# A change to a kernel

A Trainium2 kernel in raw Bass. Each change is traced through the code before it is run; then its result is given, and at the end why.

## The inputs

The reference program's inputs, by name, type and shape:

~~~text
x: float32 [16, 512, 128]
adj: float32 [512, 512]
L0_gnn_alpha_train: float32 [512]
L0_gnn_w: float32 [128, 128]
L0_gnn_d: float32 [128]
L0_gnn_fc_in_w: float32 [128, 128]
L0_gnn_fc_in_b: float32 [128]
L1_gnn_W_lin: float32 [128, 128]
L1_gnn_W_val: float32 [128, 128]
L1_gnn_a: float32 [4, 32]
L1_gnn_W_out: float32 [128, 128]
L1_gnn_src: int32 [256]
L1_gnn_dst: int32 [256]
~~~

## The kernel

This version passes the check below. Parts that the changes do not touch are left out, as marked.

~~~python
from contextlib import ExitStack
from math import comb
import concourse.bass as bass
from concourse import mybir
ALU = mybir.AluOpType
ACT = mybir.ActivationFunctionType
AX_X = mybir.AxisListType.X
F32 = mybir.dt.float32
F32R = mybir.dt.float32r
BF16 = mybir.dt.bfloat16
I32 = mybir.dt.int32
U32 = mybir.dt.uint32
P = 128
STEPS = 8
DT = 1.0 / STEPS
POW = 3
LN_EPS = 1e-5
LOG_EPS = 1e-8
SLOPE = 0.2
FAR = -1e30
LEAST = -3e38
def gnn_two_layers(nc, x, adj, alpha, w, d, fc_w, fc_b, W_lin, W_val, a, W_out, src, dst, out):
    B, N, D = x.shape
    E = src.shape[0]
    HEADS, DH = a.shape
    NT = N // P
    ET = E // P
    GB = 4
    NG = B // GB
    W = GB * D
    GH = GB * HEADS
    BLOCKS = (STEPS + POW) // POW
    assert D == P and N == NT * P and E == 2 * P and NT == 4 and BLOCKS == 3 and W == 512
    with ExitStack() as ctx:
        def sb(name, shape, dt=F32, where=ctx):
            return where.enter_context(nc.sbuf_tensor(name, shape, dt))
        def sem(name):
            return ctx.enter_context(nc.semaphore(name))
        X = sb("X", [P, NG, GB, NT, D])
        MT = [sb(f"MT{j}_{k}", [P, NT, N], F32R) for j in (1, 2, 3) for k in ("hi", "lo")]
        M1h, M1l, M2h, M2l, M3h, M3l = MT
        Zh = sb("Zh", [P, POW, BLOCKS * D], F32R)
        Zl = sb("Zl", [P, POW, BLOCKS * D], F32R)
        TB = sb("TB", [P, NT, D])
        gat = sb("gat", [P, NT, 2 * E], F32R)
        scat = sb("scat", [P, ET, N], F32R)
# ... lines 47 to 50 left out
        apad = sb("apad", [P, GB, GH])
        lgrow = sb("lgrow", [GH, E])
        far = sb("far", [GH, E + 1], BF16)
        same = sb("same", [GH, E + 1], BF16)
        mean1 = sb("mean1", [P, NG * GB * NT])
        rstd1 = sb("rstd1", [P, NG * GB * NT])
        stats = sb("stats", [P, GB * NT, 6])
        lnw = sb("lnw", [P, 6, GB * NT])
# ... lines 59 to 67 left out
        selr = sb("selr", [GH, GB, P], F32R)
        atth = sb("atth", [GH, E], F32R)
        attl = sb("attl", [GH, E], F32R)
        sm = [sb(f"sm{i}", [GH, E]) for i in range(3)]
        with ExitStack() as before:
            lr = sb("lr", [P, 2 * E], F32, before)
            lrt = sb("lrt", [P, 2 * E], F32, before)
        avh = sb("avh", [P, 2, E], F32R)
        avl = sb("avl", [P, 2, E], F32R)
        with ExitStack() as early:
            A = sb("A", [P, NT, N], F32, early)
# ... lines 79 to 101 left out
        B1 = sb("B1", [P, NT, W])
        Ch = sb("Ch", [P, NT, W], F32R)
        Cl = sb("Cl", [P, NT, W], F32R)
        Gh = sb("Gh", [P, 2, 2 * E], F32R)
        Gl = sb("Gl", [P, 2, 2 * E], F32R)
# ... lines 107 to 114 left out
        norm2 = sb("norm2", [P, 2, GB * NT])
# ... lines 116 to 128 left out
        bank = [ctx.enter_context(nc.psum_tensor(f"bank{i}", [P, 512], F32)) for i in range(8)]
        PV, PZ, PA, PL = bank[0:2], bank[2:4], bank[4:6], bank[6:8]
        VB = PV + PA[1:2]
# ... lines 132 to 139 left out
            """.split()
        S = type("Semaphores", (), {n: sem(n) for n in names})
        ld_adj = [sem(f"ld_adj{h}") for h in range(2)]
        x_loaded = [sem(f"x_loaded{g}") for g in range(NG)]
        x_d = x.rearrange("(g b) (p t) d -> g p b t d", b=GB, t=NT)
        out_d = out.rearrange("(g b) (p t) d -> g p b t d", b=GB, t=NT)
        def xg(g, b=None, t=None):
            v = X[:, bass.ds(g, 1), :, :, :]
            if t is None:
                return v[:, :, b, :, :].rearrange("p o t d -> p (o t) d")
            if b is None:
                return v[:, :, :, t, :].rearrange("p o b d -> p (o b) d")
            return v[:, :, b, t, :].rearrange("p o d -> p (o d)")
        def ht(t):
            return (lrt if t % 2 else lr)[:, :]
        def gather_bank(b, last):
            return (PL + PV if last else PL + PL)[b][:, :]
        def gathered(p, last):
            if last:
                return B2h[:, 2 * p:2 * p + 2, :], B2l[:, 2 * p:2 * p + 2, :]
            return Gh[:, :, :], Gl[:, :, :]
        def weighted(p):
            return (Gh[:, 0, :], Gl[:, 0, :]) if p else (
                avh[:, :, :].rearrange("p b e -> p (b e)"), avl[:, :, :].rearrange("p b e -> p (b e)"))
        def leaked(p, last):
            return B1[:, 0, :] if last and p else lr[:, :]
        def sloped(p, last):
            return B1[:, 1, :] if last and p else lrt[:, :]
        def project_banks(p, last):
            return PV if last and p else PL
        def part(t):
            return slice(t * P, (t + 1) * P)
        block = ctx.enter_context(nc.Block())
        @block.sync
        def _(sp):
            for t in range(0, NT, 2):
                sp.dma_start(A[:, t:t + 2, :], adj.rearrange("(p t) m -> p t m", t=NT)[:, t:t + 2, :]).then_inc(ld_adj[t // 2], 16)
            sp.wait_ge(S.ld_alpha, 16)
            sp.dma_start(X[:, 0, :, :, :], x_d[0]).then_inc(x_loaded[0], 16)
            for i, m in enumerate((W_lin, W_val, W_out)):
                sp.dma_start(wraw[:, 1 + i, :], m).then_inc(S.ld_l1, 16)
            sp.dma_start(small[:, 5:6], a.rearrange("h (e o) -> (h e) o", o=1)).then_inc(S.ld_a, 16)
            for g in range(1, NG):
                sp.dma_start(X[:, g, :, :, :], x_d[g]).then_inc(x_loaded[g], 16)
            for i, e in enumerate((src, dst)):
                sp.dma_start(irow[:, i, :], e.partition_broadcast(P)).then_inc(S.ld_idx, 16)
                sp.dma_start(icol[:, i, :], e.rearrange("(p t) -> p t", t=ET)).then_inc(S.ld_idx, 16)
            with sp.Fori(0, NG - 1) as g:
                sp.wait_ge(S.s_out, g * NT + NT)
                sp.dma_start(out_d[bass.ds(g, 1)].rearrange("o p b t d -> (o p) b t d"),
                             X[:, bass.ds(g, 1), :, :, :].rearrange("p o b t d -> p (o b) t d")).then_inc(S.stored, 16)
            for t in range(NT):
                sp.wait_ge(S.s_out, (NG - 1) * NT + t + 1)
                sp.dma_start(out_d[NG - 1][:, :, t, :], X[:, NG - 1, :, t, :]).then_inc(S.stored, 16)
            sp.wait_ge(S.stored, 16 * (NG - 1 + NT))
        @block.gpsimd
        def _(pool):
            exact = dict(allow_small_or_imprecise_dtypes=True)
# ... lines 198 to 230 left out
            def body(g, last):
                x0_norm(g, 2)
                x0_norm(g, 3)
                if not last:
                    x0_norm(g + 1, 0)
                add_bias(g)
                if not last:
                    x0_norm(g + 1, 1)
# ... lines 239 to 244 left out
        def _(pe):
            def product(o, ah, al, bh, bl, start, stop):
                pe.matmul(o, ah, bh, start=start, stop=False)
                pe.matmul(o, ah, bl, start=False, stop=False)
                return pe.matmul(o, al, bh, start=False, stop=stop)
# ... lines 250 to 381 left out
            def cube(g, t, stage):
# ... lines 383 to 394 left out
                for m in range(NT):
                    if t == 0 and stage == 1:
                        pe.wait_ge(S.z_lo, g * (GB * NT) + ((GB - 1) * NT + m + 1))
                    elif t == 0:
                        pe.wait_ge(S.c_lo, g * NT + (m + 1))
                    mm = product(PA[t % 2][:, :], M3h[:, m, part(t)], M3l[:, m, part(t)], bh[:, m, :], bl[:, m, :],
                                 m == 0, m == NT - 1)
                mm.then_inc(S.a1_mm if stage == 1 else S.a2_mm, 1)
            def gather(g, b, last=False):
                if b == 2 and not last:
                    pe.wait_ge(S.u_lr, g * 2 + 1)
                elif b == 3 and not last:
                    pe.wait_ge(S.q_cp, g * 2 + 1)
                o = gather_bank(b, last)
                for t in range(NT):
                    if b == 0:
                        pe.wait_ge(S.h_lo, g * NT + (t + 1))
                    pe.matmul(o, Ch[:, t, part(b)], gat[:, t, :], start=(t == 0), stop=False)
                    mm = pe.matmul(o, Cl[:, t, part(b)], gat[:, t, :], start=False, stop=(t == NT - 1))
                mm.then_inc(S.g_mm, 1)
            def project(g, p, last=False):
                pe.wait_ge(S.g_lo, g * GB + (2 * p + 2))
                gh, gl = gathered(p, last)
                ub, qb = project_banks(p, last)
                product(ub[:, :], linh[:, :], linl[:, :], gh[:, :, 0:E], gl[:, :, 0:E], True, True).then_inc(S.u_mm, 1)
                product(qb[:, :], valh[:, :], vall[:, :], gh[:, :, E:2 * E], gl[:, :, E:2 * E], True, True).then_inc(S.q_mm, 1)
            def scores(g, p, last=False):
                pe.wait_ge(S.u_lr, g * 2 + (p + 1))
                if p == 0:
                    pe.wait_ge(S.a2_out, g * NT + NT)
                for b in range(2 * p, 2 * p + 2):
                    mm = pe.matmul(PA[0][0:GH, 0:E], apad[:, b, :], leaked(p, last)[:, (b % 2) * E:(b % 2 + 1) * E],
                                   start=(b == 0), stop=(b == GB - 1))
                mm.then_inc(S.e_mm, 1)
            def spread(g, p, last=False):
                if p == 0:
                    pe.wait_ge(S.attn_ready, g + 1)
                if not last:
                    pe.wait_ge(S.z_lo, (g + 1) * (GB * NT) + (GB * NT - 1 + p))
                for b in range(2 * p, 2 * p + 2):
                    for m in (atth, attl):
                        mm = pe.matmul(PZ[p][:, (b % 2) * E:(b % 2 + 1) * E], selr[:, b, :], m[:, :],
                                       start=(m is atth), stop=(m is attl))
                mm.then_inc(S.bc_mm, 1)
            def project_out(g, p, last=False):
                pe.wait_ge(S.av_lo, g * 2 + (p + 1))
                if p == 0:
                    pe.wait_ge(S.u_lr, g * 2 + 2)
                    pe.wait_ge(S.q_cp, g * 2 + 2)
                vh, vl = weighted(p)
                for t in range(ET):
                    for b in range(2 * p, 2 * p + 2):
                        at = slice((b % 2) * E + t * P, (b % 2) * E + (t + 1) * P)
                        mm = product(PL[t][:, part(b)], vh[:, at], vl[:, at],
                                     outh[:, :], outl[:, :], True, True)
                mm.then_inc(S.y_mm, 1)
            def scatter(g, t):
                if t >= 2:
                    pe.wait_ge(S.s_out, g * NT + (t - 1))
                if t == 1:
                    pe.wait_ge(S.y_lo, g * ET + 2)
                for r in range(ET):
                    if t == 0:
                        pe.wait_ge(S.y_lo, g * ET + (r + 1))
                    pe.matmul(PL[t % 2][:, :], scat[:, r, part(t)], Gh[:, r, :], start=(r == 0), stop=False)
                    mm = pe.matmul(PL[t % 2][:, :], scat[:, r, part(t)], Gl[:, r, :], start=False, stop=(r == ET - 1))
                mm.then_inc(S.s_mm, 1)
            def first_body():
                powers(0, 0)
                powers(0, 1)
                setup_square(3, 0, NT - 1)
# ... lines 466 to 483 left out
            def body(g, last):
# ... lines 485 to 507 left out
                cube(g, 3, 1)
                project_out(l, 0)
                project_out(l, 1)
                for t in range(NT):
                    cube(g, t, 2)
                    if t and not last:
                        scatter(l, t - 1)
                for t in range(0 if last else NT - 1, NT):
                    scatter(l, t)
            setup_features()
            setup_transposes(2, NT)
            setup_square(2, 0, NT)
# ... lines 520 to 522 left out
                body(g, False)
            body(NG - 1, True)
            l = NG - 1
            for b in range(GB):
                gather(l, b, True)
            for p in range(2):
                project(l, p, True)
            for p in range(2):
                scores(l, p, True)
            for p in range(2):
                spread(l, p, True)
            for p in range(2):
                project_out(l, p, True)
            for t in range(NT):
                scatter(l, t)
        @block.scalar
        def _(act):
            def copy(o, i):
                return act.activation(o, i, ACT.Copy)
            def x0_round(g, b):
# ... lines 543 to 547 left out
            def powers(g, b, j0=0, j1=POW):
                n = g * GB + b
                for j in range(j0, j1):
                    act.wait_ge(S.v_mm, g * (GB * POW) + (b * POW + j + 1))
                    if j == 0 and not (type(g) is int and g == 0 and b < 2):
                        act.wait_ge(S.z_mm, n * NT - NT)
                    copy(Vh[:, b % 2, j, :], VB[j][:, :]).then_inc(S.v_hi, 1)
# ... lines 555 to 572 left out
            def second_std(g):
                act.wait_ge(S.ln2_var, g + 1)
                act.activation(lnw[:, 4, :], lnw[:, 3, :], ACT.Sqrt).then_inc(S.ln2_std, 1)
# ... lines 576 to 580 left out
            def gather(g, b, last=False):
                act.wait_ge(S.g_mm, g * GB + (b + 1))
                if b == 2 and not last:
                    act.wait_ge(S.q_mm, g * 2 + 1)
                copy(gathered(b // 2, last)[0][:, b % 2, :], gather_bank(b, last)).then_inc(S.g_hi, 1)
            def project(g, p, last=False):
                act.wait_ge(S.u_mm, g * 2 + (p + 1))
                ub, qb = project_banks(p, last)
                act.activation(sloped(p, last), ub[:, :], ACT.Copy, scale=SLOPE).then_inc(S.u_t, 1)
                act.wait_ge(S.q_mm, g * 2 + (p + 1))
                copy(vv[:, 2 * p:2 * p + 2, :].rearrange("p b e -> p (b e)"), qb[:, :]).then_inc(S.q_cp, 1)
            def exponent(g):
                act.wait_ge(S.e_shift, g + 1)
                act.activation(sm[2][:, :], sm[1][:, :], ACT.Exp).then_inc(S.e_exp, 1)
            def attention_round(g):
                act.wait_ge(S.att_full, g + 1)
                copy(atth[:, :], sm[1][:, :]).then_inc(S.att_hi, 1)
            def weigh(g, p, last=False):
                act.wait_ge(S.av_f, g * 2 + (p + 1))
                copy(weighted(p)[0],
                     vv[:, 2 * p:2 * p + 2, :].rearrange("p b e -> p (b e)")).then_inc(S.av_hi, 1)
            def edge_out(g, t):
                if t == 0:
                    act.wait_ge(S.y_mm, g * 2 + 2)
                copy(Gh[:, t, :], PL[t][:, :]).then_inc(S.y_hi, 1)
            def setup():
                act.dma_start(small[:, 0:NT], alpha.rearrange("(p t) -> p t", t=NT)).then_inc(S.ld_alpha, 16)
                act.dma_start(wraw[:, 0, :], w).then_inc(S.ld_w, 16)
                act.dma_start(small[:, 4:5], d.rearrange("(p o) -> p o", o=1)).then_inc(S.ld_cols, 16)
# ... lines 610 to 697 left out
            def body(g, last):
# ... lines 699 to 735 left out
                    x0_round(g + 1, 1)
                for t in range(ET):
                    edge_out(l, t)
                second_std(g)
            setup()
            first_body()
            with act.Fori(1, NG - 1) as g:
                body(g, False)
            body(NG - 1, True)
            l = NG - 1
            for t in range(NT):
                second_round(l, t)
            for b in range(GB):
                gather(l, b, True)
            for p in range(2):
                project(l, p, True)
            exponent(l)
            attention_round(l)
            for p in range(2):
                weigh(l, p, True)
            for t in range(ET):
                edge_out(l, t)
        @block.vector
        def _(dve):
            def tt(o, x_, y_, op):
                return dve.tensor_tensor(o, x_, y_, op)
            def ts(o, x_, s1, s2, op0, op1=None):
                return dve.tensor_scalar(o, x_, s1, s2, op0, op1) if op1 is not None else dve.tensor_scalar(o, x_, s1, s2, op0)
            def stt(o, x_, s, y_, op0, op1):
                return dve.scalar_tensor_tensor(out=o, in0=x_, scalar=s, in1=y_, op0=op0, op1=op1)
            def low(o, v, hi):
                return tt(o, v, hi.bitcast(F32), ALU.subtract)
            def norm_mean(count, step, var, mean_out):
                st = stats[:, :, :]
                me, ve, mo, vo = st[:, :, 1], st[:, :, 2], st[:, :, 4], st[:, :, 5]
                tt(lnw[:, 0, :], me, mo, ALU.add)
                tt(lnw[:, 1, :], me, mo, ALU.subtract)
                tt(lnw[:, 2, :], ve, vo, ALU.add).then_inc(step, 1)
                dve.wait_ge(step, count + 1)
                tt(lnw[:, 1, :], lnw[:, 1, :], lnw[:, 1, :], ALU.mult)
                ts(mean_out, lnw[:, 0, :], 0.5, None, ALU.mult).then_inc(step, 1)
                dve.wait_ge(step, count + 2)
                stt(lnw[:, 2, :], lnw[:, 1, :], D / 4.0, lnw[:, 2, :], ALU.mult, ALU.add).then_inc(step, 1)
                dve.wait_ge(step, count + 3)
                ts(lnw[:, 3, :], lnw[:, 2, :], 1.0 / D, LN_EPS, ALU.mult, ALU.add).then_inc(var, 1)
            def norm_rstd(g, count, step, std, rstd_out):
                dve.wait_ge(std, g + 1)
                dve.reciprocal(lnw[:, 5, :], lnw[:, 4, :]).then_inc(step, 1)
                dve.wait_ge(step, count + 4)
                tt(lnw[:, 0, :], lnw[:, 5, :], lnw[:, 5, :], ALU.mult).then_inc(step, 1)
                dve.wait_ge(step, count + 5)
                tt(lnw[:, 0, :], lnw[:, 0, :], lnw[:, 3, :], ALU.mult).then_inc(step, 1)
                dve.wait_ge(step, count + 6)
                ts(lnw[:, 0, :], lnw[:, 0, :], -0.5, 1.5, ALU.mult, ALU.add).then_inc(step, 1)
                dve.wait_ge(step, count + 7)
                tt(rstd_out, lnw[:, 5, :], lnw[:, 0, :], ALU.mult).then_inc(step, 1)
                dve.wait_ge(step, count + NORM_STEPS)
            NORM_STEPS = 8
            def first_stats(g, b):
# ... lines 795 to 816 left out
            def x0_low(g, b):
                dve.wait_ge(S.x0_hi, g * GB + (b + 1))
                stt(x0l[:, b % 2, :, :].rearrange("p t d -> p (t d)"), xt[:, :], 0.0,
                    x0h[:, b % 2, :, :].rearrange("p t d -> p (t d)").bitcast(F32), ALU.max, ALU.subtract).then_inc(S.x0_lo, 1)
            def powers(g, b, j0=0, j1=POW):
                for j in range(j0, j1):
                    dve.wait_ge(S.v_hi, g * (GB * POW) + (b * POW + j + 1))
                    low(Vl[:, b % 2, j, :], VB[j][:, :], Vh[:, b % 2, j, :]).then_inc(S.v_lo, 1)
# ... lines 825 to 835 left out
            def first_layer(g, t):
                dve.wait_ge(S.tb_added, g * NT + (t + 1))
                dve.wait_ge(S.a2_mm, g * NT + (t + 1))
                tt(xg(g, None, t), PA[t % 2][:, :].rearrange("p (b d) -> p b d", b=GB), xg(g, None, t), ALU.add).then_inc(S.a2_out, 1)
                dve.wait_ge(S.a2_out, g * NT + (t + 1))
                dve.memset(carrier[:, :], 0.0)
                for b in range(GB):
                    mm = dve.bn_stats(stats[:, b * NT + t, :], xg(g, b, t))
                mm.then_inc(S.ln2_step, 1)
            L2 = NT + NORM_STEPS
            def second_mean(g):
                dve.wait_ge(S.ln2_step, g * L2 + NT)
                norm_mean(g * L2 + NT, S.ln2_step, S.ln2_var, norm2[:, 0, :])
            def second_rstd(g):
                norm_rstd(g, g * L2 + NT, S.ln2_step, S.ln2_std, norm2[:, 1, :])
# ... lines 851 to 858 left out
            def second_low(g, t):
                dve.wait_ge(S.h_hi, g * NT + (t + 1))
                stt(Cl[:, t, :], ht(t), 0.0, Ch[:, t, :].bitcast(F32), ALU.max, ALU.subtract).then_inc(S.h_lo, 1)
            def gather(g, b, last=False):
                dve.wait_ge(S.g_hi, g * GB + (b + 1))
                gh, gl = gathered(b // 2, last)
                low(gl[:, b % 2, :], gather_bank(b, last), gh[:, b % 2, :]).then_inc(S.g_lo, 1)
            def leaky(g, p, last=False):
                dve.wait_ge(S.u_t, g * 2 + (p + 1))
                tt(leaked(p, last), project_banks(p, last)[0][:, :], sloped(p, last), ALU.max).then_inc(S.u_lr, 1)
            SOFT = 7
            def scan(o, mask, v, first, op0, op1):
                return dve.tensor_tensor_scan(o, mask, v, first, op0, op1)
# ... lines 872 to 888 left out
            def softmax_divide(g, half):
                dve.wait_ge(S.soft_step, g * SOFT + 5 + half)
                dve.reciprocal(sm[0][:, half * P:(half + 1) * P], sm[1][:, half * P:(half + 1) * P]).then_inc(S.soft_step, 1)
                if half:
                    dve.wait_ge(S.soft_step, g * SOFT + 7)
                    tt(sm[1][:, :], sm[2][:, :], sm[0][:, :], ALU.mult).then_inc(S.att_full, 1)
            def attention_low(g):
                dve.wait_ge(S.att_hi, g + 1)
                low(attl[:, :], sm[1][:, :], atth[:, :]).then_inc(S.attn_ready, 1)
            def weigh(g, p):
                dve.wait_ge(S.bc_mm, g * 2 + (p + 1))
                v = vv[:, 2 * p:2 * p + 2, :].rearrange("p b e -> p (b e)")
                tt(v, PZ[p][:, :], v, ALU.mult).then_inc(S.av_f, 1)
            def weigh_low(g, p, last=False):
                dve.wait_ge(S.av_hi, g * 2 + (p + 1))
                hi_, lo_ = weighted(p)
                low(lo_, vv[:, 2 * p:2 * p + 2, :].rearrange("p b e -> p (b e)"), hi_).then_inc(S.av_lo, 1)
            def edge_out(g, t):
                dve.wait_ge(S.y_hi, g * ET + (t + 1))
                low(Gl[:, t, :], PL[t][:, :], Gh[:, t, :]).then_inc(S.y_lo, 1)
            def second_layer(g, t):
                dve.wait_ge(S.s_mm, g * NT + (t + 1))
                tt(xg(g, None, t), PL[t % 2][:, :].rearrange("p (b d) -> p b d", b=GB), xg(g, None, t), ALU.add).then_inc(S.s_out, 1)
            def setup():
                dve.wait_ge(S.iota_done, 1)
                ts(ident[:, :], idgrid, 0.0, None, ALU.is_equal).then_inc(S.id_done, 1)
                ts(stack[:, 0, D:2 * D], idgrid, 0.0, None, ALU.is_equal).then_inc(S.r_sb, 1)
                ts(identr[:, :], idgrid, 0.0, None, ALU.is_equal)
                dve.wait_ge(S.sig_done, 1)
                ts(scol_col[:, :], small[:, 16:16 + NT], DT / 2, None, ALU.mult)
                ts(ccol[:, :], small[:, 16:16 + NT], -DT / 2, 1.0 - DT, ALU.mult, ALU.add).then_inc(S.m_step, 1)
                for t in range(NT):
                    if t == 2:
# ... lines 922 to 1164 left out
            def body(g, last):
# ... lines 1166 to 1225 left out
                    x0_low(g + 1, 1)
                for t in range(ET):
                    edge_out(l, t)
                for t in range(NT):
                    first_layer(g, t)
                    if t and not last:
                        second_layer(l, t - 1)
                second_mean(g)
                for t in range(0 if last else NT - 1, NT):
                    second_layer(l, t)
            setup()
            first_body()
            with dve.Fori(1, NG - 1) as g:
                body(g, False)
            body(NG - 1, True)
            l = NG - 1
            second_rstd(l)
            for t in range(NT):
                second_norm(l, t)
                if t:
                    second_low(l, t - 1)
            second_low(l, NT - 1)
            for b in range(GB):
                gather(l, b, True)
            for p in range(2):
                leaky(l, p, True)
            softmax_max(l)
            softmax_shift(l)
            for h in range(2):
                softmax_sum(l, h)
            for h in range(2):
                softmax_divide(l, h)
            attention_low(l)
            for p in range(2):
                weigh(l, p)
            for p in range(2):
                weigh_low(l, p, True)
            for t in range(ET):
                edge_out(l, t)
            for t in range(NT):
                second_layer(l, t)
def kernel(x, adj, L0_gnn_alpha_train, L0_gnn_w, L0_gnn_d, L0_gnn_fc_in_w, L0_gnn_fc_in_b,
           L1_gnn_W_lin, L1_gnn_W_val, L1_gnn_a, L1_gnn_W_out, L1_gnn_src, L1_gnn_dst):
    import numpy as np
# ... lines 1270 to 1276 left out
    for name, value in given.items():
        v = np.ascontiguousarray(value)
        arrays[f"in_{name}"] = v
        args.append(nc.dram_tensor(f"in_{name}", v.shape, mybir.dt.from_np(v.dtype), kind="ExternalInput").ap())
    out = nc.dram_tensor("out", arrays["in_x"].shape, F32, kind="ExternalOutput").ap()
# ... lines 1282 to 1284 left out
~~~

## The check

Each version is built for the chip and then run in the instruction-level simulator with its race detector on. The run must end, and the outputs must be finite and agree with the reference within bounds. A version can fail by a data race, a semaphore race, a deadlock, NaN or inf, wrong values, a read of memory that it has not written, or a refusal by the build. The simulator fills memory that was never written with NaN and refuses most reads of bytes that still belong to an earlier tile.

## Change 1, to the kernel above

~~~diff
--- before.py
+++ after.py
@@ -140,6 +140,10 @@
             """.split()
         S = type("Semaphores", (), {n: sem(n) for n in names})
         ld_adj = [sem(f"ld_adj{h}") for h in range(2)]
+        E_ = type("EndSemaphores", (), {n: sem("end_" + n) for n in
+                                        "a_mm x1 h_t h_hi h_lo y_hi y_lo s_mm s_out".split()})
+        end_ln, end_var, end_std, end_steps, end_shift, end_exp, end_full = [
+            [sem(f"end_{n}{h}") for h in range(2)] for n in "ln var std soft shift exp full".split()]
         x_loaded = [sem(f"x_loaded{g}") for g in range(NG)]
         x_d = x.rearrange("(g b) (p t) d -> g p b t d", b=GB, t=NT)
         out_d = out.rearrange("(g b) (p t) d -> g p b t d", b=GB, t=NT)
@@ -152,21 +156,44 @@
             return v[:, :, b, t, :].rearrange("p o d -> p (o d)")
         def ht(t):
             return (lrt if t % 2 else lr)[:, :]
+        HW = W // 2
+        def half(h):
+            return slice(h * HW, (h + 1) * HW)
+        def xh(h, t):
+            return X[:, NG - 1, 2 * h:2 * h + 2, t, :]
+        def pairs(v):
+            return v.rearrange("p (b d) -> p b d", b=2)
+        def end_cube_bank(t):
+            return (PA + PV)[t]
+        def end_scatter_bank(h, t):
+            return (PA + (PV if h else PL))[t]
+        def end_ht(t):
+            return (lr, lrt)[t // 2][:, (t % 2) * HW:(t % 2 + 1) * HW]
+        def end_softmax(h):
+            if h == 0:
+                return sm[0][:, :], sm[1][:, :], sm[2][:, :], atth[:, :], attl[:, :]
+            return (B1[0:GH, 2, 0:E], B1[0:GH, 2, E:2 * E], B1[0:GH, 3, 0:E],
+                    Ch[0:GH, 1, 0:E], Cl[0:GH, 1, 0:E])
         def gather_bank(b, last):
-            return (PL + PV if last else PL + PL)[b][:, :]
+            return (PA + PV if last else PL + PL)[b][:, :]
         def gathered(p, last):
             if last:
                 return B2h[:, 2 * p:2 * p + 2, :], B2l[:, 2 * p:2 * p + 2, :]
             return Gh[:, :, :], Gl[:, :, :]
-        def weighted(p):
-            return (Gh[:, 0, :], Gl[:, 0, :]) if p else (
-                avh[:, :, :].rearrange("p b e -> p (b e)"), avl[:, :, :].rearrange("p b e -> p (b e)"))
+        def weighted(p, last):
+            if p == 0:
+                return avh[:, :, :].rearrange("p b e -> p (b e)"), avl[:, :, :].rearrange("p b e -> p (b e)")
+            return (Ch[:, 0, :], Cl[:, 0, :]) if last else (Gh[:, 0, :], Gl[:, 0, :])
         def leaked(p, last):
             return B1[:, 0, :] if last and p else lr[:, :]
         def sloped(p, last):
             return B1[:, 1, :] if last and p else lrt[:, :]
         def project_banks(p, last):
-            return PV if last and p else PL
+            return PZ if last and p else PL
+        def spread_bank(p, last):
+            return (PV if last else PZ)[p]
+        def scatter_bank(t, spare):
+            return (PL + (PZ if spare else PL))[t]
         def part(t):
             return slice(t * P, (t + 1) * P)
         block = ctx.enter_context(nc.Block())
@@ -188,10 +215,12 @@
                 sp.wait_ge(S.s_out, g * NT + NT)
                 sp.dma_start(out_d[bass.ds(g, 1)].rearrange("o p b t d -> (o p) b t d"),
                              X[:, bass.ds(g, 1), :, :, :].rearrange("p o b t d -> p (o b) t d")).then_inc(S.stored, 16)
-            for t in range(NT):
-                sp.wait_ge(S.s_out, (NG - 1) * NT + t + 1)
-                sp.dma_start(out_d[NG - 1][:, :, t, :], X[:, NG - 1, :, t, :]).then_inc(S.stored, 16)
-            sp.wait_ge(S.stored, 16 * (NG - 1 + NT))
+            sp.wait_ge(E_.s_out, NT)
+            sp.dma_start(out_d[NG - 1][:, 0:2], X[:, NG - 1, 0:2, :, :]).then_inc(S.stored, 16)
+            for t in range(2, NT + 1, 2):
+                sp.wait_ge(E_.s_out, NT + t)
+                sp.dma_start(out_d[NG - 1][:, 2:4, t - 2:t, :], X[:, NG - 1, 2:4, t - 2:t, :]).then_inc(S.stored, 16)
+            sp.wait_ge(S.stored, 16 * (NG - 1 + 3))
         @block.gpsimd
         def _(pool):
             exact = dict(allow_small_or_imprecise_dtypes=True)
@@ -401,18 +430,24 @@
                                  m == 0, m == NT - 1)
                 mm.then_inc(S.a1_mm if stage == 1 else S.a2_mm, 1)
             def gather(g, b, last=False):
+                if last:
+                    pe.wait_ge(E_.x1, NT + b + 1)
                 if b == 2 and not last:
                     pe.wait_ge(S.u_lr, g * 2 + 1)
                 elif b == 3 and not last:
                     pe.wait_ge(S.q_cp, g * 2 + 1)
                 o = gather_bank(b, last)
                 for t in range(NT):
-                    if b == 0:
+                    if last and b % 2 == 0:
+                        pe.wait_ge(E_.h_lo, NT * (b // 2) + t + 1)
+                    elif b == 0:
                         pe.wait_ge(S.h_lo, g * NT + (t + 1))
                     pe.matmul(o, Ch[:, t, part(b)], gat[:, t, :], start=(t == 0), stop=False)
                     mm = pe.matmul(o, Cl[:, t, part(b)], gat[:, t, :], start=False, stop=(t == NT - 1))
                 mm.then_inc(S.g_mm, 1)
             def project(g, p, last=False):
+                if last and p == 0:
+                    pe.wait_ge(S.s_out, g * NT)
                 pe.wait_ge(S.g_lo, g * GB + (2 * p + 2))
                 gh, gl = gathered(p, last)
                 ub, qb = project_banks(p, last)
@@ -420,45 +455,70 @@
                 product(qb[:, :], valh[:, :], vall[:, :], gh[:, :, E:2 * E], gl[:, :, E:2 * E], True, True).then_inc(S.q_mm, 1)
             def scores(g, p, last=False):
                 pe.wait_ge(S.u_lr, g * 2 + (p + 1))
-                if p == 0:
+                if p == 0 and not last:
                     pe.wait_ge(S.a2_out, g * NT + NT)
                 for b in range(2 * p, 2 * p + 2):
-                    mm = pe.matmul(PA[0][0:GH, 0:E], apad[:, b, :], leaked(p, last)[:, (b % 2) * E:(b % 2 + 1) * E],
-                                   start=(b == 0), stop=(b == GB - 1))
+                    mm = pe.matmul(PA[p if last else 0][0:GH, 0:E], apad[:, b, :], leaked(p, last)[:, (b % 2) * E:(b % 2 + 1) * E],
+                                   start=(b == 0 or (last and b == 2)), stop=(b == GB - 1 or (last and b == 1)))
                 mm.then_inc(S.e_mm, 1)
             def spread(g, p, last=False):
-                if p == 0:
-                    pe.wait_ge(S.attn_ready, g + 1)
+                if last or p == 0:
+                    pe.wait_ge(S.attn_ready, g + 1 + p)
                 if not last:
                     pe.wait_ge(S.z_lo, (g + 1) * (GB * NT) + (GB * NT - 1 + p))
                 for b in range(2 * p, 2 * p + 2):
-                    for m in (atth, attl):
-                        mm = pe.matmul(PZ[p][:, (b % 2) * E:(b % 2 + 1) * E], selr[:, b, :], m[:, :],
-                                       start=(m is atth), stop=(m is attl))
+                    for i, m in enumerate(end_softmax(p)[3:] if last else (atth[:, :], attl[:, :])):
+                        mm = pe.matmul(spread_bank(p, last)[:, (b % 2) * E:(b % 2 + 1) * E], selr[:, b, :], m,
+                                       start=(i == 0), stop=(i == 1))
                 mm.then_inc(S.bc_mm, 1)
             def project_out(g, p, last=False):
                 pe.wait_ge(S.av_lo, g * 2 + (p + 1))
-                if p == 0:
-                    pe.wait_ge(S.u_lr, g * 2 + 2)
-                    pe.wait_ge(S.q_cp, g * 2 + 2)
-                vh, vl = weighted(p)
+                if last or p == 0:
+                    pe.wait_ge(S.u_lr, g * 2 + (p + 1 if last else 2))
+                    pe.wait_ge(S.q_cp, g * 2 + (p + 1 if last else 2))
+                vh, vl = weighted(p, last)
                 for t in range(ET):
                     for b in range(2 * p, 2 * p + 2):
                         at = slice((b % 2) * E + t * P, (b % 2) * E + (t + 1) * P)
-                        mm = product(PL[t][:, part(b)], vh[:, at], vl[:, at],
+                        mm = product(project_banks(p, last)[t][:, part(b)], vh[:, at], vl[:, at],
                                      outh[:, :], outl[:, :], True, True)
                 mm.then_inc(S.y_mm, 1)
-            def scatter(g, t):
-                if t >= 2:
+            def scatter(g, t, spare):
+                if t >= 2 and not spare:
                     pe.wait_ge(S.s_out, g * NT + (t - 1))
                 if t == 1:
                     pe.wait_ge(S.y_lo, g * ET + 2)
                 for r in range(ET):
                     if t == 0:
                         pe.wait_ge(S.y_lo, g * ET + (r + 1))
-                    pe.matmul(PL[t % 2][:, :], scat[:, r, part(t)], Gh[:, r, :], start=(r == 0), stop=False)
-                    mm = pe.matmul(PL[t % 2][:, :], scat[:, r, part(t)], Gl[:, r, :], start=False, stop=(r == ET - 1))
+                    o = scatter_bank(t, spare)[:, :]
+                    pe.matmul(o, scat[:, r, part(t)], Gh[:, r, :], start=(r == 0), stop=False)
+                    mm = pe.matmul(o, scat[:, r, part(t)], Gl[:, r, :], start=False, stop=(r == ET - 1))
                 mm.then_inc(S.s_mm, 1)
+            def end_cube(h):
+                for t in range(NT):
+                    if h == 0 and t == 0:
+                        pe.wait_ge(S.a1_sum, NG * NT - 1)
+                        pe.wait_ge(S.v_lo, NG * GB * POW)
+                    if h:
+                        pe.wait_ge(E_.x1, t + 1)
+                    for m in range(NT):
+                        if h == 0 and t == 0:
+                            pe.wait_ge(S.c_lo, (NG - 1) * NT + m + 1)
+                        mm = product(end_cube_bank(t)[:, 0:HW], M3h[:, m, part(t)], M3l[:, m, part(t)],
+                                     Ch[:, m, half(h)], Cl[:, m, half(h)], m == 0, m == NT - 1)
+                    mm.then_inc(E_.a_mm, 1)
+            def end_scatter(h):
+                for t in range(NT):
+                    o = end_scatter_bank(h, t)[:, 0:HW]
+                    if h and t < 2:
+                        pe.wait_ge(E_.s_out, t + 1)
+                    for r in range(ET):
+                        if t == 0 or (t == 2 and h == 0):
+                            pe.wait_ge(E_.y_lo, h * ET + r + 1)
+                        pe.matmul(o, scat[:, r, part(t)], Gh[:, r, half(h)], start=(r == 0), stop=False)
+                        mm = pe.matmul(o, scat[:, r, part(t)], Gl[:, r, half(h)], start=False, stop=(r == ET - 1))
+                    mm.then_inc(E_.s_mm, 1)
             def first_body():
                 powers(0, 0)
                 powers(0, 1)
@@ -508,12 +568,16 @@
                 cube(g, 3, 1)
                 project_out(l, 0)
                 project_out(l, 1)
-                for t in range(NT):
-                    cube(g, t, 2)
-                    if t and not last:
-                        scatter(l, t - 1)
+                if last:
+                    end_cube(0)
+                    end_cube(1)
+                for t in range(NT):
+                    if not last:
+                        cube(g, t, 2)
+                        if t:
+                            scatter(l, t - 1, False)
                 for t in range(0 if last else NT - 1, NT):
-                    scatter(l, t)
+                    scatter(l, t, last)
             setup_features()
             setup_transposes(2, NT)
             setup_square(2, 0, NT)
@@ -523,18 +587,17 @@
                 body(g, False)
             body(NG - 1, True)
             l = NG - 1
-            for b in range(GB):
-                gather(l, b, True)
             for p in range(2):
+                gather(l, 2 * p, True)
+                gather(l, 2 * p + 1, True)
                 project(l, p, True)
-            for p in range(2):
                 scores(l, p, True)
-            for p in range(2):
-                spread(l, p, True)
-            for p in range(2):
-                project_out(l, p, True)
-            for t in range(NT):
-                scatter(l, t)
+            spread(l, 0, True)
+            project_out(l, 0, True)
+            end_scatter(0)
+            spread(l, 1, True)
+            project_out(l, 1, True)
+            end_scatter(1)
         @block.scalar
         def _(act):
             def copy(o, i):
@@ -597,12 +660,31 @@
                 copy(atth[:, :], sm[1][:, :]).then_inc(S.att_hi, 1)
             def weigh(g, p, last=False):
                 act.wait_ge(S.av_f, g * 2 + (p + 1))
-                copy(weighted(p)[0],
+                copy(weighted(p, last)[0],
                      vv[:, 2 * p:2 * p + 2, :].rearrange("p b e -> p (b e)")).then_inc(S.av_hi, 1)
             def edge_out(g, t):
                 if t == 0:
                     act.wait_ge(S.y_mm, g * 2 + 2)
                 copy(Gh[:, t, :], PL[t][:, :]).then_inc(S.y_hi, 1)
+            def end_round(h, t):
+                act.wait_ge(E_.h_t, h * NT + t + 1)
+                act.activation(Ch[:, t, half(h)], end_ht(t), ACT.Relu).then_inc(E_.h_hi, 1)
+            def end_sqrt(h):
+                act.wait_ge(end_var[h], 1)
+                act.activation(lnw[:, 4, 8 * h:8 * h + 8], lnw[:, 3, 8 * h:8 * h + 8], ACT.Sqrt).then_inc(end_std[h], 1)
+            def end_exponent(h):
+                _, shifted, raised, _, _ = end_softmax(h)
+                act.wait_ge(end_shift[h], 1)
+                act.activation(raised, shifted, ACT.Exp).then_inc(end_exp[h], 1)
+            def end_attention(h):
+                _, full, _, hi_, _ = end_softmax(h)
+                act.wait_ge(end_full[h], 1)
+                copy(hi_, full).then_inc(S.att_hi, 1)
+            def end_edges(h):
+                for t in range(ET):
+                    if t == 0:
+                        act.wait_ge(S.y_mm, (NG - 1) * 2 + h + 1)
+                    copy(Gh[:, t, half(h)], project_banks(h, True)[t][:, half(h)]).then_inc(E_.y_hi, 1)
             def setup():
                 act.dma_start(small[:, 0:NT], alpha.rearrange("(p t) -> p t", t=NT)).then_inc(S.ld_alpha, 16)
                 act.dma_start(wraw[:, 0, :], w).then_inc(S.ld_w, 16)
@@ -736,25 +818,36 @@
                     x0_round(g + 1, 1)
                 for t in range(ET):
                     edge_out(l, t)
-                second_std(g)
+                if not last:
+                    second_std(g)
             setup()
             first_body()
             with act.Fori(1, NG - 1) as g:
                 body(g, False)
             body(NG - 1, True)
             l = NG - 1
+            end_sqrt(0)
             for t in range(NT):
-                second_round(l, t)
-            for b in range(GB):
-                gather(l, b, True)
-            for p in range(2):
-                project(l, p, True)
-            exponent(l)
-            attention_round(l)
-            for p in range(2):
-                weigh(l, p, True)
-            for t in range(ET):
-                edge_out(l, t)
+                end_round(0, t)
+            end_sqrt(1)
+            for t in range(2):
+                end_round(1, t)
+            gather(l, 0, True)
+            end_round(1, 2)
+            gather(l, 1, True)
+            end_round(1, 3)
+            project(l, 0, True)
+            gather(l, 2, True)
+            gather(l, 3, True)
+            end_exponent(0)
+            project(l, 1, True)
+            end_exponent(1)
+            end_attention(0)
+            weigh(l, 0, True)
+            end_attention(1)
+            end_edges(0)
+            weigh(l, 1, True)
+            end_edges(1)
         @block.vector
         def _(dve):
             def tt(o, x_, y_, op):
@@ -765,30 +858,30 @@
                 return dve.scalar_tensor_tensor(out=o, in0=x_, scalar=s, in1=y_, op0=op0, op1=op1)
             def low(o, v, hi):
                 return tt(o, v, hi.bitcast(F32), ALU.subtract)
-            def norm_mean(count, step, var, mean_out):
-                st = stats[:, :, :]
+            def norm_mean(count, step, var, mean_out, cols=slice(0, GB * NT)):
+                st = stats[:, cols, :]
                 me, ve, mo, vo = st[:, :, 1], st[:, :, 2], st[:, :, 4], st[:, :, 5]
-                tt(lnw[:, 0, :], me, mo, ALU.add)
-                tt(lnw[:, 1, :], me, mo, ALU.subtract)
-                tt(lnw[:, 2, :], ve, vo, ALU.add).then_inc(step, 1)
+                tt(lnw[:, 0, cols], me, mo, ALU.add)
+                tt(lnw[:, 1, cols], me, mo, ALU.subtract)
+                tt(lnw[:, 2, cols], ve, vo, ALU.add).then_inc(step, 1)
                 dve.wait_ge(step, count + 1)
-                tt(lnw[:, 1, :], lnw[:, 1, :], lnw[:, 1, :], ALU.mult)
-                ts(mean_out, lnw[:, 0, :], 0.5, None, ALU.mult).then_inc(step, 1)
+                tt(lnw[:, 1, cols], lnw[:, 1, cols], lnw[:, 1, cols], ALU.mult)
+                ts(mean_out, lnw[:, 0, cols], 0.5, None, ALU.mult).then_inc(step, 1)
                 dve.wait_ge(step, count + 2)
-                stt(lnw[:, 2, :], lnw[:, 1, :], D / 4.0, lnw[:, 2, :], ALU.mult, ALU.add).then_inc(step, 1)
+                stt(lnw[:, 2, cols], lnw[:, 1, cols], D / 4.0, lnw[:, 2, cols], ALU.mult, ALU.add).then_inc(step, 1)
                 dve.wait_ge(step, count + 3)
-                ts(lnw[:, 3, :], lnw[:, 2, :], 1.0 / D, LN_EPS, ALU.mult, ALU.add).then_inc(var, 1)
-            def norm_rstd(g, count, step, std, rstd_out):
+                ts(lnw[:, 3, cols], lnw[:, 2, cols], 1.0 / D, LN_EPS, ALU.mult, ALU.add).then_inc(var, 1)
+            def norm_rstd(g, count, step, std, rstd_out, cols=slice(0, GB * NT)):
                 dve.wait_ge(std, g + 1)
-                dve.reciprocal(lnw[:, 5, :], lnw[:, 4, :]).then_inc(step, 1)
+                dve.reciprocal(lnw[:, 5, cols], lnw[:, 4, cols]).then_inc(step, 1)
                 dve.wait_ge(step, count + 4)
-                tt(lnw[:, 0, :], lnw[:, 5, :], lnw[:, 5, :], ALU.mult).then_inc(step, 1)
+                tt(lnw[:, 0, cols], lnw[:, 5, cols], lnw[:, 5, cols], ALU.mult).then_inc(step, 1)
                 dve.wait_ge(step, count + 5)
-                tt(lnw[:, 0, :], lnw[:, 0, :], lnw[:, 3, :], ALU.mult).then_inc(step, 1)
+                tt(lnw[:, 0, cols], lnw[:, 0, cols], lnw[:, 3, cols], ALU.mult).then_inc(step, 1)
                 dve.wait_ge(step, count + 6)
-                ts(lnw[:, 0, :], lnw[:, 0, :], -0.5, 1.5, ALU.mult, ALU.add).then_inc(step, 1)
+                ts(lnw[:, 0, cols], lnw[:, 0, cols], -0.5, 1.5, ALU.mult, ALU.add).then_inc(step, 1)
                 dve.wait_ge(step, count + 7)
-                tt(rstd_out, lnw[:, 5, :], lnw[:, 0, :], ALU.mult).then_inc(step, 1)
+                tt(rstd_out, lnw[:, 5, cols], lnw[:, 0, cols], ALU.mult).then_inc(step, 1)
                 dve.wait_ge(step, count + NORM_STEPS)
             NORM_STEPS = 8
             def first_stats(g, b):
@@ -895,20 +988,82 @@
             def attention_low(g):
                 dve.wait_ge(S.att_hi, g + 1)
                 low(attl[:, :], sm[1][:, :], atth[:, :]).then_inc(S.attn_ready, 1)
-            def weigh(g, p):
+            def weigh(g, p, last=False):
                 dve.wait_ge(S.bc_mm, g * 2 + (p + 1))
                 v = vv[:, 2 * p:2 * p + 2, :].rearrange("p b e -> p (b e)")
-                tt(v, PZ[p][:, :], v, ALU.mult).then_inc(S.av_f, 1)
+                tt(v, spread_bank(p, last)[:, :], v, ALU.mult).then_inc(S.av_f, 1)
             def weigh_low(g, p, last=False):
                 dve.wait_ge(S.av_hi, g * 2 + (p + 1))
-                hi_, lo_ = weighted(p)
+                hi_, lo_ = weighted(p, last)
                 low(lo_, vv[:, 2 * p:2 * p + 2, :].rearrange("p b e -> p (b e)"), hi_).then_inc(S.av_lo, 1)
             def edge_out(g, t):
                 dve.wait_ge(S.y_hi, g * ET + (t + 1))
                 low(Gl[:, t, :], PL[t][:, :], Gh[:, t, :]).then_inc(S.y_lo, 1)
-            def second_layer(g, t):
+            def second_layer(g, t, spare=False):
                 dve.wait_ge(S.s_mm, g * NT + (t + 1))
-                tt(xg(g, None, t), PL[t % 2][:, :].rearrange("p (b d) -> p b d", b=GB), xg(g, None, t), ALU.add).then_inc(S.s_out, 1)
+                tt(xg(g, None, t), scatter_bank(t, spare)[:, :].rearrange("p (b d) -> p b d", b=GB), xg(g, None, t), ALU.add).then_inc(S.s_out, 1)
+            def end_first(h, t):
+                if h == 0:
+                    dve.wait_ge(S.tb_added, (NG - 1) * NT + t + 1)
+                dve.wait_ge(E_.a_mm, h * NT + t + 1)
+                tt(xh(h, t), pairs(end_cube_bank(t)[:, 0:HW]), xh(h, t), ALU.add).then_inc(E_.x1, 1)
+                dve.wait_ge(E_.x1, h * NT + t + 1)
+                for b in range(2 * h, 2 * h + 2):
+                    mm = dve.bn_stats(stats[:, b * NT + t, :], X[:, NG - 1, b, t, :])
+                mm.then_inc(end_ln[h], 1)
+            def end_mean(h):
+                dve.wait_ge(end_ln[h], NT)
+                norm_mean(NT, end_ln[h], end_var[h], norm2[:, 0, 8 * h:8 * h + 8], slice(8 * h, 8 * h + 8))
+            def end_rstd(h):
+                norm_rstd(0, NT, end_ln[h], end_std[h], norm2[:, 1, 8 * h:8 * h + 8], slice(8 * h, 8 * h + 8))
+            def end_norm(h, t):
+                if h:
+                    dve.wait_ge(E_.h_lo, t + 1)
+                for i in range(2):
+                    n = (2 * h + i) * NT + t
+                    mm = ts(end_ht(t)[:, part(i)], X[:, NG - 1, 2 * h + i, t, :], norm2[:, 0, n:n + 1], norm2[:, 1, n:n + 1],
+                            ALU.subtract, ALU.mult)
+                mm.then_inc(E_.h_t, 1)
+            def end_low(h, t):
+                dve.wait_ge(E_.h_hi, h * NT + t + 1)
+                stt(Cl[:, t, half(h)], end_ht(t), 0.0, Ch[:, t, half(h)].bitcast(F32), ALU.max, ALU.subtract).then_inc(E_.h_lo, 1)
+            def end_soft(h, step):
+                r0, r1, r2, hi_, lo_ = end_softmax(h)
+                done = end_steps[h]
+                if step == 0:
+                    dve.wait_ge(S.e_mm, (NG - 1) * 2 + h + 1)
+                    tt(r0, PA[h][0:GH, 0:E], lgrow[:, :], ALU.add).then_inc(done, 1)
+                elif step == 1:
+                    dve.wait_ge(done, 1)
+                    scan(r1, far[:, 0:E], r0, LEAST, ALU.add, ALU.max).then_inc(done, 1)
+                elif step == 2:
+                    dve.wait_ge(done, 2)
+                    scan(r2[:, ::-1], far[:, 1:E + 1][:, ::-1], r1[:, ::-1], LEAST, ALU.add, ALU.max).then_inc(done, 1)
+                elif step == 3:
+                    dve.wait_ge(done, 3)
+                    tt(r1, r0, r2, ALU.subtract).then_inc(end_shift[h], 1)
+                elif step == 4:
+                    dve.wait_ge(end_exp[h], 1)
+                    scan(r0, same[:, 0:E], r2, 0.0, ALU.mult, ALU.add).then_inc(done, 1)
+                elif step == 5:
+                    dve.wait_ge(done, 4)
+                    scan(r1[:, ::-1], same[:, 1:E + 1][:, ::-1], r0[:, ::-1], 0.0, ALU.mult, ALU.max).then_inc(done, 1)
+                elif step == 6:
+                    dve.wait_ge(done, 5)
+                    dve.reciprocal(r0, r1).then_inc(done, 1)
+                elif step == 7:
+                    dve.wait_ge(done, 6)
+                    tt(r1, r2, r0, ALU.mult).then_inc(end_full[h], 1)
+                else:
+                    dve.wait_ge(S.att_hi, NG - 1 + h + 1)
+                    low(lo_, r1, hi_).then_inc(S.attn_ready, 1)
+            def end_edges(h):
+                for t in range(ET):
+                    dve.wait_ge(E_.y_hi, h * ET + t + 1)
+                    low(Gl[:, t, half(h)], project_banks(h, True)[t][:, half(h)], Gh[:, t, half(h)]).then_inc(E_.y_lo, 1)
+            def end_second(h, t):
+                dve.wait_ge(E_.s_mm, h * NT + t + 1)
+                tt(xh(h, t), pairs(end_scatter_bank(h, t)[:, 0:HW]), xh(h, t), ALU.add).then_inc(E_.s_out, 1)
             def setup():
                 dve.wait_ge(S.iota_done, 1)
                 ts(ident[:, :], idgrid, 0.0, None, ALU.is_equal).then_inc(S.id_done, 1)
@@ -1226,44 +1381,85 @@
                     x0_low(g + 1, 1)
                 for t in range(ET):
                     edge_out(l, t)
-                for t in range(NT):
-                    first_layer(g, t)
-                    if t and not last:
-                        second_layer(l, t - 1)
-                second_mean(g)
-                for t in range(0 if last else NT - 1, NT):
-                    second_layer(l, t)
+                if not last:
+                    for t in range(NT):
+                        first_layer(g, t)
+                        if t:
+                            second_layer(l, t - 1)
+                    second_mean(g)
+                    second_layer(l, NT - 1)
             setup()
             first_body()
             with dve.Fori(1, NG - 1) as g:
                 body(g, False)
             body(NG - 1, True)
             l = NG - 1
-            second_rstd(l)
             for t in range(NT):
-                second_norm(l, t)
-                if t:
-                    second_low(l, t - 1)
-            second_low(l, NT - 1)
-            for b in range(GB):
-                gather(l, b, True)
-            for p in range(2):
-                leaky(l, p, True)
-            softmax_max(l)
-            softmax_shift(l)
-            for h in range(2):
-                softmax_sum(l, h)
-            for h in range(2):
-                softmax_divide(l, h)
-            attention_low(l)
-            for p in range(2):
-                weigh(l, p)
-            for p in range(2):
-                weigh_low(l, p, True)
-            for t in range(ET):
-                edge_out(l, t)
+                end_first(0, t)
+            end_mean(0)
+            end_first(1, 0)
+            end_rstd(0)
+            end_norm(0, 0)
+            end_norm(0, 1)
+            end_low(0, 0)
+            end_first(1, 1)
+            end_low(0, 1)
+            end_norm(0, 2)
+            end_norm(0, 3)
+            end_low(0, 2)
+            end_first(1, 2)
+            end_low(0, 3)
+            end_first(1, 3)
+            end_mean(1)
+            second_layer(l - 1, 0, True)
+            second_layer(l - 1, 1, True)
+            end_rstd(1)
+            end_norm(1, 0)
+            end_norm(1, 1)
+            end_low(1, 0)
+            gather(l, 0, True)
+            end_low(1, 1)
+            end_norm(1, 2)
+            end_norm(1, 3)
+            gather(l, 1, True)
+            end_low(1, 2)
+            end_low(1, 3)
+            second_layer(l - 1, 2, True)
+            second_layer(l - 1, 3, True)
+            leaky(l, 0, True)
+            end_soft(0, 0)
+            end_soft(0, 1)
+            gather(l, 2, True)
+            end_soft(0, 2)
+            end_soft(0, 3)
+            gather(l, 3, True)
+            end_soft(0, 4)
+            leaky(l, 1, True)
+            end_soft(0, 5)
+            end_soft(1, 0)
+            end_soft(0, 6)
+            end_soft(1, 1)
+            end_soft(0, 7)
+            end_soft(1, 2)
+            end_soft(0, 8)
+            end_soft(1, 3)
+            weigh(l, 0, True)
+            end_soft(1, 4)
+            weigh_low(l, 0, True)
+            end_soft(1, 5)
+            end_soft(1, 6)
+            end_soft(1, 7)
+            end_edges(0)
+            end_soft(1, 8)
+            weigh(l, 1, True)
+            end_second(0, 0)
+            end_second(0, 1)
+            weigh_low(l, 1, True)
+            end_second(0, 2)
+            end_second(0, 3)
+            end_edges(1)
             for t in range(NT):
-                second_layer(l, t)
+                end_second(1, t)
 def kernel(x, adj, L0_gnn_alpha_train, L0_gnn_w, L0_gnn_d, L0_gnn_fc_in_w, L0_gnn_fc_in_b,
            L1_gnn_W_lin, L1_gnn_W_val, L1_gnn_a, L1_gnn_W_out, L1_gnn_src, L1_gnn_dst):
     import numpy as np
~~~

### Trace

1. The diff in order.
- Semaphores: nine `E_` names plus seven pairs (`end_ln` to `end_full`), 23 in all.
- Helpers: `half`, `xh`, `pairs`, `end_cube_bank`, `end_scatter_bank`, `end_ht`, `end_softmax`; `gather_bank`, `weighted` and `project_banks` get new last-group banks and buffers; `spread_bank` and `scatter_bank` are new.
- sync: the last group is stored in three DMAs on `E_.s_out`.
- PE: waits and banks in `gather`, `project`, `scores`, `spread`, `project_out`, `scatter`; new `end_cube` and `end_scatter`; body and tail order.
- ACT: `end_round`, `end_sqrt`, `end_exponent`, `end_attention`, `end_edges`; new tail order.
- DVE: `cols` in the norms, `end_first` to `end_second`, the nine-step `end_soft`; new interleaved tail.

2. Stores. `end_second` increments `E_.s_out` eight times. The waits are NT=4, then NT+2=6 and NT+4=8, and `X` halves 0:2 and 2:4 match `xh`. Three DMAs make the total 16*(NG-1+3). The counts agree.

3. `end_cube` against `end_first`. `E_.a_mm` goes 1..4 for h=0 and 5..8 for h=1. `end_cube(1)` reuses bank t after `pe.wait_ge(E_.x1, t + 1)`, which follows the DVE read of that bank. `end_first(1, t)` waits for 4+t+1. Does an early `end_round(0, t)` overwrite `Ch[:, t, half(0)]` while `end_cube(0)` reads it? It needs `h_t`, which follows `end_rstd(0)`, which follows all four `a_mm` of half 0. The write is ordered. `end_cube(1)` reads only `half(1)`.

4. `gather(l, b, True)` writes PA[0], PA[1], PV[0], PV[1] after `E_.x1` reaches 5, 6, 7, 8, so `end_first(1, b)` has read the bank. Operands: b=0 waits for `h_lo` 1..4, and b=2 for 5..8. These cover the column halves used.

5. Does ACT `project(l, 0, True)` write `lrt` through `sloped` while DVE `end_low(1, 2)` and `end_low(1, 3)` still read it? `g_lo` for b=1 is raised before those two, so `g_lo` alone would not order them. PE `project` also has `pe.wait_ge(S.s_out, g * NT)`, the value (NG-1)*4, reached only by `second_layer(l - 1, 3, True)`. DVE issues that after `end_low(1, 3)`, and its queue is strict FIFO. `u_mm` comes after it, so `lrt` is guarded. The same wait frees PL and PZ for the projections.

6. `scores` in the last group: PA[0] for p=0 and PA[1] for p=1, each with its own start and stop. Rows of the other pair come from the padded `apad`, and `selr` is meant to pick one sample's rows. The code that fills both is left out. PA[0] and PA[1] were read by DVE `gather` before `g_lo` reached 2 of this group, which `project` waits for.

7. Half 1 of the softmax lives in `B1[0:GH, 2, ...]`, `B1[0:GH, 3, ...]`, `Ch[0:GH, 1, ...]` and `Cl[0:GH, 1, ...]`. `leaked` and `sloped` for p=1 use B1 rows 0 and 1, so the two do not overlap. `Ch` row 1 is written by `end_attention(1)`, after `e_mm` of p=1, which PE raises after all four gathers that read `Ch`.

8. Tail order for the engines, first part.
- ACT: `end_sqrt(0)`, rounds 0..3 of half 0, `end_sqrt(1)`, rounds 0 and 1 of half 1, `gather 0`, `end_round(1, 2)`, `gather 1`, `end_round(1, 3)`, `project(l, 0)`.
- DVE provides `h_t` 5 and 6 through `end_norm(1, 0)` and `end_norm(1, 1)` before its own `gather(l, 0)`. `h_t` 7 and 8 come before its `gather(l, 1)`.
- PE gather 0 needs `h_lo` 4 and `x1` 5, both already raised.
This part moves on.

9. Second part, with counts.
- DVE: `second_layer` 2 and 3, then `leaky(l, 0)` waits for `u_t`, from ACT `project(l, 0)`. PE `scores(0)` follows, then `e_mm` = (NG-1)*2+1, then `end_soft(0, 0)`.
- DVE `gather(l, 2)` needs `g_hi`, which ACT issues next. Steps 2 and 3 of half 0 raise `end_shift[0]`.
- DVE `gather(l, 3)`, then `end_soft(0, 4)` waits for `end_exp[0]`, from ACT `end_exponent(0)` after its gather 3.
- ACT `project(l, 1)` raises `u_t`, DVE `leaky(l, 1)` raises `u_lr`, and PE `scores(1)` raises `e_mm` to (NG-1)*2+2.
- DVE: `end_soft(0, 5)`, `(1, 0)`, `(0, 6)`, `(1, 1)`, `(0, 7)`, `(1, 2)`. Step 7 raises `end_full[0]`. All of these have their inputs.

10. What does ACT issue after `project(l, 1, True)`? The lines are `end_exponent(1)`, `end_attention(0)`, `weigh(l, 0, True)`. `end_exponent(1)` begins with `act.wait_ge(end_shift[1], 1)`. The only increment of `end_shift[1]` is step 3 of half 1: `tt(r1, r0, r2, ALU.subtract).then_inc(end_shift[h], 1)`.

11. Where does DVE reach `end_soft(1, 3)`? The tail reads `end_soft(0, 7)`, `end_soft(1, 2)`, `end_soft(0, 8)`, `end_soft(1, 3)`. Step 8 of half 0 is the `else` branch: `dve.wait_ge(S.att_hi, NG - 1 + h + 1)`, which is NG for h=0. `attention_round` raises `att_hi` once per earlier group. Its own consumer waits for g+1, so groups 0..NG-2 give NG-1. The missing increment is `copy(hi_, full).then_inc(S.att_hi, 1)` in `end_attention(0)`, which ACT has behind `end_exponent(1)`.

12. The cycle is as follows. ACT stands at `end_shift[1]` >= 1, owed by DVE `end_soft(1, 3)`. DVE stands at `att_hi` >= NG, owed by ACT `end_attention(0)`. Could another increment release either? `end_shift[1]` has no other writer. The calls in the printed tail show no other `att_hi` increment; part of the ACT body is left out, but an extra one there would already upset `attention_low` in every group. Each engine executes its stream in order, so neither passes its wait. PE then waits in `spread(l, 0, True)` for `attn_ready` NG, and sync waits for `E_.s_out` 4, so neither can help.

13. Remaining places, briefly. `weighted(1, True)` uses `Ch[:, 0, :]`, read last by the gathers, so it is free. `spread_bank` PV is free after `g_lo` of b=2 and b=3. `end_scatter(0)` uses PL[0] and PL[1] at t=2 and t=3 after both `y_lo`. `end_scatter(1)` waits on `E_.s_out` 1 and 2 before reusing PA. These come after the stuck point in any case.

14. Weighing. The lines before the softmax tail show ordered accesses as far as they are printed. The ACT and DVE orders of `end_exponent(1)`, `end_attention(0)`, `end_soft(0, 8)` and `end_soft(1, 3)` form a closed wait that no schedule avoids. Left-out lines (parts of body, the setups, `softmax_*`) do not bear on these four calls. The forecast is that the run stops in a deadlock in the last group's softmax.

Verdict before the run: it deadlocks (chance of passing: 2 in 100).

### Result

The version deadlocked.

~~~text
DeadlockException: Deadlock detected!
simulate(): machine quiescent with 34 timeline(s) still parked — deadlock:
  core 0 I-2315: parked on SemWait { wait: SyncWait { sync_type: semaphore, id: 188, ant_name: Some("attn_ready"), wait_mode: sem_ge_imm, wait_value: Some(4), wait_reg: None }, receive_overhead_ns: 29 }
  core 0 I-3032: parked on SemWait { wait: SyncWait { sync_type: semaphore, id: 219, ant_name: Some("end_shift1"), wait_mode: sem_ge_imm, wait_value: Some(1), wait_reg: None }, receive_overhead_ns: 8 }
[cut]
~~~

## Trying a fix

Step 12 found this cycle. Line I-3032, parked on `end_shift1` >= 1, is ACT in `end_exponent(1)`; I-2315, on `attn_ready` >= 4, is PE in `spread(l, 0, True)`, with NG = 4. The DVE line is not visible in the cut message.

~~~diff
--- before.py
+++ after.py
@@ -1442,6 +1442,6 @@
             end_soft(0, 7)
             end_soft(1, 2)
+            end_soft(1, 3)
             end_soft(0, 8)
-            end_soft(1, 3)
             weigh(l, 0, True)
             end_soft(1, 4)
~~~

Step 3 of half 1 needs only `end_steps[1]` at 3, so `end_shift[1]` rises before DVE waits for `att_hi`. ACT can then pass `end_exponent(1)` and reach `end_attention(0)`. No count, buffer or bank changes, and the two softmax halves use separate storage. The later printed waits have suppliers in order. The remaining risk is a race or wrong value after the old stopping point, likely only through left-out code. Chance of passing: 85 in 100.

The patched version passed the check.

The run confirms that the patch cures the fault in the simulator; the patched version was not run on a chip. No wait is added or removed. Half 0's `end_soft(0, 8)` now stands behind half 1's `end_soft(1, 3)`, which the ACT stream already required, since ACT holds `end_attention(0)` behind `end_exponent(1)`. The order of those two ACT calls is the other place to mend.

## Why change 1 failed

The rule that decides the case is that each engine works through its own stream in order, which the Trainium skill's "PSUM — Partial Sum Buffer" states for the ScalarE and VectorE queues. Before the change, the ACT tail had a single `exponent` ahead of `attention_round`, and the DVE tail had a single `softmax_shift` ahead of `attention_low`. The skill's "Debugging Trainium Hangs" lists unsatisfiable semaphore waits as a hang cause, so a chip would hang too (not run).

The trace in hindsight. The forecast of the trace was right, and steps 10 to 12 decided it. The recount agrees: with NG = 4, the earlier groups give `att_hi` 3 and step 8 of half 0 needs 4. Step 12 is wrong that the printed tail shows no other `att_hi` increment: `end_attention(1)` has one too, but ACT has it behind `end_exponent(1)` as well, so it cannot release DVE. Steps 11 and 12 take one `att_hi` increment per earlier group from partly left-out body code. Step 6 leaves the filling of `apad` and `selr` open. The failing result settles the ACT wait on `end_shift[1]` and the PE wait in `spread`. The patched version, which swaps only two DVE calls and passes, bears out the cycle. It uses the same masks, banks and buffers, and its pass speaks for them in the simulator only.

To carry over. When work is interleaved or reordered on engines that wait for each other, write their streams side by side and check that no wait stands ahead, in its own stream, of an increment that must come, directly or through other engines, before that wait can be met.
